# A change to a kernel

A Trainium2 kernel in raw Bass. Each change is traced through the code before it is run; then its result is given, and at the end why.

## The inputs

The reference program's inputs, by name, type and shape:

~~~text
x: float32 [16, 128, 512]
ctx_1024: float32 [16, 128, 256]
fside_BxSx2_0: float32 [16, 128, 2]
L0_xattn_Wq: float32 [512, 512]
L0_xattn_Wkv: float32 [256, 1024]
L0_xattn_Wout: float32 [512, 512]
L0_xattn_bout: float32 [512]
L0_ffn_gate_w: float32 [16, 512]
L0_ffn_bias: float32 [16]
L0_ffn_shared_w1: float32 [352, 512]
L0_ffn_shared_w3: float32 [352, 512]
L0_ffn_shared_w2: float32 [512, 352]
L0_ffn_w1: float32 [16, 352, 512]
L0_ffn_w3: float32 [16, 352, 512]
L0_ffn_w2: float32 [16, 512, 352]
~~~

## The kernel

This version passes the check below. Parts that the changes do not touch are left out, as marked.

~~~python
from contextlib import ExitStack
from math import pi
import concourse.bass as bass
from concourse import mybir
F32 = mybir.dt.float32
F16 = mybir.dt.float16
U32 = mybir.dt.uint32
I32 = mybir.dt.int32
ACT = mybir.ActivationFunctionType
ALU = mybir.AluOpType
AX_X = mybir.AxisListType.X
P = 128
B = 16
DIM, CTX_DIM = 512, 256
KC, KCC = DIM // P, CTX_DIM // P
HEADS, HD = 32, 16
PAIRS = HEADS // 2
STACK = 4 * HD
CH = 4
NCH = HEADS // CH
HALF = HEADS // 2
# ... lines 22 to 28 stand in the diff
W13 = 2 * INNER
ICH = [(0, P), (P, P), (2 * P, INNER - 2 * P)]
T = B * P
GROUPS = B * TOPK
LEAST = (T * TOPK) // (SUB * P)
TILES = LEAST + E - 1
SUBS = SUB * TILES
SHARED = B // SUB
# ... lines 37 to 40 left out
class TileSems:
    def __init__(self, sem):
# ... lines 43 to 46 left out
        self.g_done = sem("g_done")
        self.u_done = sem("u_done")
        self.act_ready = sem("act_ready")
        self.hidden_ready = sem("hidden_ready")
        self.hT_done = sem("hT_done")
# ... lines 52 to 55 left out
def build(nc, x, ctxT, pos, wq, wkv, wo, bout, gateT, gbias, s13, s2, e13, e2, out):
    with ExitStack() as stack:
# ... lines 58 to 62 left out
            return stack.enter_context(nc.semaphore(name))
        xn2_dram = nc.dram_tensor("xn2_dram", [T, 2 * DIM], F16, kind="Internal").ap()
        xn2T_dram = nc.dram_tensor("xn2T_dram", [T, 2 * DIM], F16, kind="Internal").ap()
        stream = sb("stream", [P, B, DIM])
# ... lines 67 to 74 stand in the diff
        gbias_sb = sb("gbias_sb", [P, E])
        pos_sb = sb("pos_sb", [P, B, 2])
        ident = sb("ident", [P, P])
        ident16 = sb("ident16", [P, P], F16)
        before = sb("before", [P, P], F16)
        ones16 = sb("ones16", [P, P], F16)
# ... lines 81 to 94 left out
        used_twice_too = sb("used_twice_too", [P, 10 * DIM])
# ... lines 96 to 109 left out
        logits = sb("logits", [P, B, E])
        score = sb("score", [P, B, E])
# ... lines 112 to 117 left out
        mask16 = sb("mask16", [P, GROUPS, E], F16)
# ... lines 119 to 127 left out
        slot_tile = sb("slot_tile", [P, GROUPS])
        slot_row = sb("slot_row", [P, GROUPS])
        slot_u = sb("slot_u", [P, GROUPS], U32)
        token_no = sb("token_no", [P, GROUPS])
        row_no = sb("row_no", [P, P])
        spare_no = sb("spare_no", [P, SUBS])
        gate_hi = sb("gate_hi", [P, GROUPS], F16)
        gate_lo = sb("gate_lo", [P, GROUPS], F16)
        gate_at = sb("gate_at", [P, SUBS])
        token_at = sb("token_at", [P, SUBS])
# ... lines 138 to 145 stand in the diff
        tile_expert_i = sb("tile_expert_i", [P, TILES], I32)
        tile_new = sb("tile_new", [P, TILES], I32)
        tiles_in_use = sb("tiles_in_use", [P, 1], I32)
        from_rows = sb("from_rows", [P, SUBS], U32)
        to_rows = sb("to_rows", [P, SUBS], U32)
        w13 = sb("w13", [P, 2, KC, W13])
        w2 = sb("w2", [P, 2, len(ICH), DIM])
        wq_in = w13[:, 0].rearrange("p c n -> p (c n)")[:, 0:KC * DIM].rearrange("p (c n) -> p c n", c=KC)
        wkv_in = w13[:, 1].rearrange("p c n -> p (c n)")[:, 0:KCC * 2 * DIM].rearrange("p (c n) -> p c n", c=KCC)
        wo_in = w2[:].rearrange("p b c n -> p (b c n)")[:, 0:KC * DIM].rearrange("p (c n) -> p c n", c=KC)
        from_at = sb("from_at", [P, 2, SUB], U32)
        to_at = sb("to_at", [P, 2, SUB], U32)
        W2N = len(ICH) * DIM
        each = 2 * (KC * W13 + W2N) // 2
        def split_in(words):
# ... lines 161 to 168 stand in the diff
        hidden = sb("hidden", [P, len(ICH) * P])
        hiddenT = sb("hiddenT", [P, 2, len(ICH), P], F16)
        xn2_parts = sb("xn2_parts", [P, 2, 2, DIM], F16)
        p_tr = ps("p_tr", [P, KC, P])
        p_qk = ps("p_qk", [P, DIM])
        p_v = ps("p_v", [P, DIM])
        p_st32 = ps("p_st", [P, 512])
        p_st = p_st32[:].bitcast(F16).rearrange("p (n t) -> p n t", t=P)
        p_sc = [ps(f"p_sc{n}", [P, CH * P]) for n in range(3)]
# ... lines 178 to 188 stand in the diff
        cleared = sem("cleared"); ident_ready = sem("ident_ready"); consts = sem("consts"); zeroed = sem("zeroed")
        trig = sem("trig"); sines = sem("sines"); rot_setup = sem("rot_setup"); tables_ready = sem("tables_ready"); w_bout = sem("w_bout");
        ln1_step = sem("ln1_step"); rstd1_ready = sem("rstd1_ready")
        xnT_done = sem("xnT_done"); xnT_hi = sem("xnT_hi"); xnT_lo = sem("xnT_lo")
        q_done = sem("q_done"); k_done = sem("k_done"); v_done = sem("v_done"); v_ready = sem("v_ready")
# ... lines 194 to 199 left out
        stacked = [sem(f"stacked{g}") for g in range(4)]
        qT_ready = [sem(f"qT_ready{g}") for g in range(2)]; kT_ready = [sem(f"kT_ready{g}") for g in range(2)]
        scored = sem("scored"); max_ready = sem("max_ready")
        negT_done = sem("negT_done"); negT_ready = sem("negT_ready")
        shifted = sem("shifted"); exp_ready = sem("exp_ready")
        pv_done = sem("pv_done"); summed_v_kept = sem("summed_v_kept"); recip_ready = sem("recip_ready")
        spread_done = sem("spread_done"); attn_ready = sem("attn_ready")
# ... lines 207 to 210 left out
        xn2_stored = sem("xn2_stored"); xn2T_stored = sem("xn2T_stored"); gate_done = sem("gate_done"); logits_kept = sem("logits_kept")
        gate_exp = sem("gate_exp"); route = sem("route"); masks_ready = sem("masks_ready")
# ... lines 213 to 218 left out
        hi13 = sem("hi13"); lo13 = sem("lo13")
        hi2 = sem("hi2"); lo2 = sem("lo2")
        sems = TileSems(sem)
# ... lines 222 to 233 left out
        def pipeline(body, eng, first, last, loop_from, loops, ahead=()):
            def step(b, par):
                def on(d, part, *args):
                    if isinstance(b, int) and b + d == 0 and part in ahead:
                        return
                    if not isinstance(b, int) or 0 <= b + d < B:
                        part(b + d, (par + d) % 2, *args)
                body(b, on)
            for b in range(first, loop_from):
                step(b, b % 2)
            with eng.Fori(0, loops) as r:
                for u in range(2):
                    step(r * 2 + (loop_from + u), (loop_from + u) % 2)
            for b in range(loop_from + 2 * loops, last + 1):
                step(b, b % 2)
# ... lines 249 to 251 left out
        def pairs(body, eng, ahead=None, halves=False):
            kinds = ["shared"] * SHARED + ["routed"] * TILES + [None] * 2
            parts = [(u,) for u in range(SUB)] if halves else [()]
# ... lines 255 to 279 left out
            done = SHARED + LEAST - 2
# ... lines 281 to 288 left out
        def _(sp):
# ... lines 290 to 306 left out
            def store_xn2T(b, par):
                sp.wait_ge(xn2T_ready, b + 1)
                if later(b, 1):
                    sp.wait_ge(xn2T_stored, b * 16)
                sp.dma_start(xn2T_dram[bass.ds(b * P, P)], xn2T[:].rearrange("p a c t -> p (a c t)")).then_inc(xn2T_stored, 16)
            def load_ctx(b, half):
                if later(b, 2):
                    sp.wait_ge(ctx_lo, b - 1)
                sp.wait_ge(ctx_loaded, b * 16)
                sp.dma_start(ctx_sb[:, half], ctxT[bass.ds(b, 1)].rearrange("o (c p) t -> p (o c) t", p=P)).then_inc(ctx_loaded, 16)
            def step(b, on):
# ... lines 318 to 324 stand in the diff
            load_ctx(2, 0)
            load_ctx(3, 1)
            sp.wait_ge(w_lo, KCC + 2 * KC)
            sp.dma_start(w13[:, 0], s13.rearrange("(c p) n -> p c n", p=P)).then_inc(w_shared, 16)
            sp.dma_start(w2[:, 0, 0:2, :], s2[0:2 * P].rearrange("(c p) n -> p c n", p=P)).then_inc(w_shared, 16)
            sp.dma_start(w2[0:ICH[2][1], 0, 2, :], s2[2 * P:INNER]).then_inc(w_shared, 16)
            pipeline(step, sp, 0, B, 2, (B - 6) // 2)
            sp.wait_ge(xn2_stored, B * 16 + 16)
            def expert_of(j, kept):
                e = sp.value_load(tile_expert_i[0:1, bass.ds(j - SHARED, 1)], min_val=0, max_val=E - 1)
                new = {"cond": sp.value_load(tile_new[0:1, bass.ds(j - SHARED, 1)], min_val=0, max_val=1)} if kept else {}
                return e, new
            def load_weights(j, par, kept):
                e, new = expert_of(j, kept)
                done = split_no(j - 2) if kept else 1
                sp.wait_ge(lo13, done * KC)
                sp.dma_start(w13[:, par], e13[bass.ds(e, 1)].rearrange("o (c p) n -> p (o c) n", p=P), **new).then_inc(w13_loaded[par], 16)
                sp.wait_ge(lo2, done * len(ICH))
                sp.dma_start(w2[:, par, 0:2, :], e2[bass.ds(e, 1), 0:2 * P].rearrange("o (c p) n -> p (o c) n", p=P), **new).then_inc(w2_loaded[par], 16)
                sp.dma_start(w2[0:ICH[2][1], par, 2, :], e2[bass.ds(e, 1), 2 * P:INNER].rearrange("o p n -> (o p) n"), **new).then_inc(w2_loaded[par], 16)
            FIRST = SHARED // 2
            def ahead(j, par, kinds):
                if kinds[0] == "routed" and kinds[2]:
                    load_weights(j + 2, par, True)
            def pair(j, par, kinds):
                if kinds[0] == "shared":
# ... lines 351 to 353 left out
                    for u in range(SUB):
                        n = j * SUB + u
                        sp.wait_ge(sems.y_ready, n + 1)
# ... lines 357 to 361 left out
        def _(pe):
            def xn_transpose(b, par):
# ... lines 364 to 366 left out
                if later(b, 4):
                    pe.wait_ge(logits_kept, b - 3)
                for c in range(KC):
                    mm = pe.transpose(p_tr[:, c, :], xn[:, c * P:(c + 1) * P], ident[:])
                mm.then_inc(xnT_done, 1)
            PARTS = [(0, 0), (0, 1), (1, 0)]
            def product(to, rows, w, c, last):
                for r_part, w_part in PARTS:
                    mm = pe.matmul(to, rows[:, r_part, c, :], w[:, w_part, c, :],
                                   start=(c == 0 and r_part + w_part == 0), stop=(c == last and r_part == 1))
                return mm
            def project_q(b, par, c):
                if c == 0:
                    pe.wait_ge(xnT_lo, b + 1)
                    pe.wait_ge(turned_k, b * 3 + 3)
                    if not later(b, 1):
                        pe.wait_ge(w_lo, KCC + KC)
                mm = product(p_qk[:], xnT, wq16, c, KC - 1)
                if c == KC - 1:
                    mm.then_inc(q_done, 1)
            def project_k(b, par, c):
# ... lines 388 to 393 left out
                mm = product(p_qk[:], ctx16[:, par], wkv16[:, :, :, 0:DIM], c, KCC - 1)
                if c == KCC - 1:
                    mm.then_inc(k_done, 1)
            def project_v(b, par, c):
# ... lines 398 to 403 left out
                mm = product(p_v[:], ctx16[:, par], wkv16[:, :, :, DIM:2 * DIM], c, KCC - 1)
                if c == KCC - 1:
                    mm.then_inc(v_done, 1)
            def stack_transpose(b, par, g):
# ... lines 408 to 415 left out
                for n in range(8):
                    h = g % 2 * HEADS + 2 * (8 * (g // 2) + n)
                    mm = pe.transpose(p_st[:, n, :], parts[:, h:h + 2, :].rearrange("p h k -> p (h k)"), ident16[:])
                mm.then_inc(stacked[g], 1)
            def scores(b, par, cc):
# ... lines 421 to 427 left out
                for n in range(CH):
                    for a in range(2):
                        rows = slice(a * STACK, (a + 1) * STACK)
                        mm = pe.matmul(p_scored(2 * cc + a)[:, n * P:(n + 1) * P], qT[rows, CH * cc + n, :], kT[rows, CH * cc + n, :], start=True, stop=True)
# ... lines 432 to 436 left out
            def shifted_scores(b, par, cc):
# ... lines 438 to 441 left out
                for n in range(CH):
# ... lines 443 to 445 left out
                    for a in range(2):
                        rows, at = slice(a * STACK, (a + 1) * STACK), a * STACK + CH * cc + n
                        mm = pe.matmul(p_scored(2 * cc + a)[:, n * P:(n + 1) * P], ident16[rows, at:at + 1].broadcast_to([STACK, P]), negmaxT[rows, :], start=False, stop=True)
                mm.then_inc(shifted, 1)
            def weigh_values(b, par, i):
# ... lines 451 to 460 left out
                for c in (2 * i, 2 * i + 1):
# ... lines 462 to 464 left out
                    for n in range(CH):
                        mm = pe.matmul(pv_sum[2 * HD * n:2 * HD * (n + 1), :], sum_row[:, c % 4, :], prob[:, c % RING, n * P:(n + 1) * P],
                                       start=False, stop=(c % 4 == 3), skip_group_check=True)
                mm.then_inc(pv_done, 1)
            def spread_recip(b, par, half):
                pe.wait_ge(recip_ready, b * 2 + half + 1)
                for n in range(2):
                    mm = pe.matmul(p_pv[:, n * P:(n + 1) * P], spread_to[:, n, :], recip[:], start=True, stop=True)
                mm.then_inc(spread_done, 1)
            def project_out(b, par, c):
                if c == 0:
                    pe.wait_ge(attnT_lo, b + 1)
                    if not later(b, 1):
                        pe.wait_ge(w_lo, KCC + 2 * KC)
                    last_v = B if isinstance(b, int) and b + 3 > B else b + 3
                    pe.wait_ge(v_ready, last_v)
                    if isinstance(b, int) and b + 3 > B:
                        pe.wait_ge(ln2_step, b * 5 - 4)
                mm = product(p_v[:], attnT, wo16, c, KC - 1)
                if c == KC - 1:
                    mm.then_inc(wo_done, 1)
            def xn2_transpose(b, par):
                pe.wait_ge(xn2_lo, b + 1)
                last_xn = B if isinstance(b, int) and b + 4 > B else b + 4
                pe.wait_ge(xnT_lo, last_xn)
                if later(b, 1):
                    pe.wait_ge(logits_kept, b)
                for a in range(2):
                    for c in range(KC):
                        mm = pe.transpose(p_xT[:, a, c, :], xn2_parts[:, par, a, c * P:(c + 1) * P], ident16[:])
                mm.then_inc(xn2T_done, 1)
            def gate_logits(b, par):
                pe.wait_ge(xn2T_ready, b + 1)
                if not later(b, 1):
                    pe.wait_ge(gate_parts, 2)
                for c in range(KC):
                    mm = product(p_tr[:, 0, 0:E], xn2T, gate16, c, KC - 1)
                mm.then_inc(gate_done, 1)
            pe.wait_ge(ident_ready, 1)
            xn_transpose(0, 0)
            def step(b, on):
# ... lines 506 to 529 left out
                on(-2, spread_recip, 0)
                on(0, xn_transpose)
                on(-1, stack_transpose, 2)
                on(-1, scores, 0)
                on(-2, weigh_values, 2)
                on(-2, weigh_values, 3)
                on(0, project_v, 0)
# ... lines 537 to 562 stand in the diff
                    mm = pe.transpose(p_hT[:, c * P:(c + 1) * P], hidden[:, c * P:(c + 1) * P], ident[:])
                mm.then_inc(sems.hT_done, 1)
            def down(n, u, j, par, kind):
                pe.wait_ge(sems.hT_hi, n + 1)
                pe.wait_ge(sems.hT_lo, n + 1)
                if later(n, 2):
                    pe.wait_ge(sems.y_ready, n - 1)
                if kind == "routed":
                    pe.wait_ge(lo2, split_no(j) * len(ICH))
                w = split["shared" if kind == "shared" else par][1]
                for c, (i, k) in enumerate(ICH):
                    for h_part, w_part in PARTS:
                        mm = pe.matmul(p_y[u][:], hiddenT[0:k, h_part, c, :], w[0:k, w_part, c, :],
                                       start=(c == 0 and h_part + w_part == 0), stop=(c == len(ICH) - 1 and h_part == 1))
# ... lines 577 to 583 stand in the diff
                              mask16[:, g:g + 1, :].broadcast_to([P, rest, E]),
                              start=False, stop=(g == GROUPS - 2))
                for g in range(GROUPS):
                    mm = pe.matmul(p_total, ones16[:], mask16[:, g, :], start=(g == 0), stop=(g == GROUPS - 1))
                mm.then_inc(counted, 1)
            def place():
                pe.wait_ge(placed, GROUPS // PLACED + 1)
                for g in range(GROUPS):
                    pe.matmul(p_table, row_is[:, g, :], number_at[:, g].rearrange("p k t -> p (k t)"), start=(g == 0), stop=False)
                    mm = pe.matmul(p_table[:, SUBS:2 * SUBS], row_is[:, g, :], gate_lo_at[:, g, :], start=False, stop=(g == GROUPS - 1))
                mm.then_inc(table_made, 1)
# ... lines 595 to 619 stand in the diff
            def xnT_copy(b, par):
                act.wait_ge(xnT_done, b + 1)
                if later(b, 1):
                    act.wait_ge(q_done, b)
                act.copy(xnT[:, 0], p_tr[:]).then_inc(xnT_hi, 1)
            def v_copy(b, par):
                act.wait_ge(v_done, b + 1)
                if later(b, 2):
                    act.wait_ge(pv_done, b * 4 - 4)
                act.activation(v_part[:, par], p_v[:].rearrange("p (m a d) -> p m a d", a=2, d=HD), ACT.Copy, scale=1 / W_SCALE).then_inc(v_ready, 1)
            def q_high(b, par):
                act.wait_ge(q_rot, b + 1)
                if later(b, 1):
                    act.wait_ge(stacked[0], b)
                    act.wait_ge(stacked[2], b)
                act.copy(parts[:, 0:HEADS, 0:HD], rot[:, 0:DIM].rearrange("p (h d) -> p h d", d=HD)).then_inc(q_hi, 1)
            def k_high(b, par):
                act.wait_ge(k_rot, b + 1)
                if later(b, 1):
                    act.wait_ge(stacked[1], b)
                    act.wait_ge(stacked[3], b)
                act.copy(parts[:, HEADS:2 * HEADS, 0:HD], rot[:, DIM:2 * DIM].rearrange("p (h d) -> p h d", d=HD)).then_inc(k_hi, 1)
            def qT_copy(b, par, half):
                act.wait_ge(stacked[2 * half], b + 1)
                if later(b, 1):
                    act.wait_ge(shifted, b * (NCH // 2) - (2 - 2 * half))
                act.copy(qT[:, 8 * half:8 * half + 8, :], p_st[:]).then_inc(qT_ready[half], 1)
            def kT_copy(b, par):
                act.wait_ge(stacked[3], b + 1)
                if later(b, 1):
                    act.wait_ge(shifted, b * (NCH // 2))
                act.copy(kT[:, 8:16, :], p_st[:]).then_inc(kT_ready[1], 1)
            def exp(b, par, c):
                act.wait_ge(shifted, b * (NCH // 2) + (c // 2 + 1))
                if later(b, 1) or c >= RING:
                    act.wait_ge(pv_done, b * 4 + (c // 2 - 1))
                act.activation(prob[:, c % RING, :], p_scored(c)[:], ACT.Exp, scale=SCALE).then_inc(exp_ready, 1)
            def summed_v_copy(b, par, half):
                act.wait_ge(pv_done, b * 4 + (2 * half + 2))
                if later(b, 1):
                    act.wait_ge(attn_ready, b * 2 - 1 + half)
                act.copy(summed_v[:, half], p_pv[:, 0:3 * P]).then_inc(summed_v_kept, 1)
            def attnT_high(b, par):
                act.wait_ge(attn_ready, b * 2 + 2)
# ... lines 664 to 666 left out
            def xn2T_copy(b, par):
                act.wait_ge(xn2T_done, b + 1)
                if later(b, 1):
                    act.wait_ge(gate_done, b)
                    act.wait_ge(xn2T_stored, b * 16)
                act.copy(xn2T[:], p_xT).then_inc(xn2T_ready, 1)
            def xn2_high(b, par):
                act.wait_ge(ln2_step, b * 5 + 5)
                if later(b, 1):
                    act.wait_ge(xn2_stored, b * 16)
                if later(b, 2):
                    act.wait_ge(xn2T_done, b - 1)
                act.copy(xn2_parts[:, par, 0], xn2[:, par]).then_inc(xn2_hi, 1)
            def ctx_high(b, par):
                act.wait_ge(ctx_loaded, b * 16 + 16)
                if later(b, 2):
                    act.wait_ge(k_done, b - 1)
                    act.wait_ge(v_done, b - 1)
                act.copy(ctx16[:, par, 0], ctx_sb[:, par]).then_inc(ctx_hi, 1)
            def weights_high(to, rows, chunks, loaded):
# ... lines 687 to 697 stand in the diff
                act.wait_ge(gate_done, b + 1)
                act.activation(logits[:, bass.ds(b, 1), :], p_tr[:, 0:1, 0:E], ACT.Copy, scale=1 / W_SCALE).then_inc(logits_kept, 1)
            weights_high(wkv16, wkv_in, KCC, w_kv)
            ctx_high(0, 0)
            xnT_copy(0, 0)
            weights_high(wq16, wq_in, KC, w_q)
# ... lines 704 to 707 left out
            def step(b, on):
# ... lines 709 to 716 left out
                on(-3, exp, 4)
                on(-3, summed_v_copy, 0)
                on(-5, keep_logits)
                on(-3, exp, 5)
# ... lines 721 to 730 stand in the diff
                if isinstance(b, int) and b == 1:
                    weights_high(wo16, wo_in, KC, w_o)
# ... lines 733 to 743 stand in the diff
                act.copy(xeT[:, u], p_xT).then_inc(sems.xeT_ready, 1)
            def gate_act(n):
                act.wait_ge(sems.g_done, n + 1)
# ... lines 747 to 752 stand in the diff
                    act.wait_ge(sems.y_done, n)
                act.copy(hiddenT[:, 0], p_hT.rearrange("p (c t) -> p c t", t=P)).then_inc(sems.hT_hi, 1)
            def w13_high(j, par, c):
                if c == 0:
                    if isinstance(j, int) and j == SHARED:
                        act.wait_ge(table_made, 1)
                    act.wait_ge(w13_loaded[par], (j - SHARED - par) * 8 + 16)
                    act.wait_ge(sems.u_done, (j - 1) * SUB)
                act.activation(split[par][0][:, 0, c], w13[:, par, c], ACT.Copy, scale=W_SCALE).then_inc(hi13, 1)
            def w2_high(j, par, c):
                if c == 0:
                    act.wait_ge(w2_loaded[par], (j - SHARED - par) * 16 + 32)
                    act.wait_ge(sems.y_done, (j - 1) * SUB)
                k = ICH[c][1]
# ... lines 767 to 775 stand in the diff
                hT_high(n)
                if split_next:
# ... lines 778 to 783 stand in the diff
                if kinds[1] == "shared":
# ... lines 785 to 796 stand in the diff
                    load_rows(n + 3, 1)
                elif kinds[1]:
                    xeT_copy(n + 3, 1)
            pairs(pair, act)
        @block.vector
        def _(dve):
            def ln(step, per, at, b, rows, stats, mv, rstd_ready, rstd, to, part):
                base = b * per + at
                if part == "stats":
                    dve.bn_stats(stats[:], rows).then_inc(step, 1)
                    dve.wait_ge(step, base + 1)
                    dve.memset(carrier_dve[:], 0.0)
                    dve.bn_aggr(mv[:], stats[:]).then_inc(step, 1)
                    dve.wait_ge(step, base + 2)
                    dve.tensor_scalar(mv[:, 1:2], mv[:, 1:2], EPS, None, ALU.add).then_inc(step, 1)
                else:
                    dve.wait_ge(rstd_ready, b + 1)
                    dve.tensor_scalar(to, rows, mv[:, 0:1], rstd[:, 0:1], ALU.subtract, ALU.mult).then_inc(step, 1)
            def row(b):
                return stream[:, bass.ds(b, 1), :].rearrange("p o d -> p (o d)")
            def ln1_stats(b, par):
# ... lines 818 to 822 left out
            def ln1_norm(b, par):
# ... lines 824 to 826 left out
            def ln2_stats(b, par):
                dve.wait_ge(ln2_step, b * 5 + 1)
                dve.memset(carrier_dve[:], 0.0)
                ln(ln2_step, 5, 1, b, row(b), stats2, mv2, rstd2_ready, rstd2, xn2[:, par, :], "stats")
            def ln2_norm(b, par):
                if later(b, 2):
                    dve.wait_ge(xn2_lo, b - 1)
                ln(ln2_step, 5, 1, b, row(b), stats2, mv2, rstd2_ready, rstd2, xn2[:, par, :], "norm")
            def xnT_low(b, par):
# ... lines 836 to 841 left out
            def residual(b, par):
                dve.wait_ge(wo_done, b + 1)
                dve.wait_ge(bias_added, b + 1)
                dve.scalar_tensor_tensor(row(b), p_v[:], 1 / W_SCALE, row(b), ALU.mult, ALU.add).then_inc(ln2_step, 1)
            def turn(rows, at, b, done, turned, kept):
                dve.wait_ge(done, b + 1)
# ... lines 848 to 850 left out
                dve.tensor_tensor(rot[:, at:at + DIM].rearrange("p (h d) -> p h d", d=HD), rows.rearrange("p (h d) -> p h d", d=HD), cos_b, ALU.mult).then_inc(turned, 1)
# ... lines 852 to 866 left out
            def kT_copy(b, par):
                dve.wait_ge(stacked[1], b + 1)
                if later(b, 1):
                    dve.wait_ge(shifted, b * (NCH // 2) - 2)
                dve.tensor_copy(kT[:, 0:8, :], p_st[:]).then_inc(kT_ready[0], 1)
            def row_max(b, par, c):
                dve.wait_ge(scored, b * (NCH // 2) + (c // 2 + 1))
                if c == 0 and later(b, 1):
                    dve.wait_ge(negT_done, b)
                at = CH * (c // 2)
                dve.tensor_reduce(negmax[:, c % 2, at:at + CH], p_scored(c)[:].rearrange("p (h t) -> p h t", t=P),
                                  AX_X, ALU.max, negate=True).then_inc(max_ready, 1)
            def neg_copy(b, par):
                dve.wait_ge(negT_done, b + 1)
                if later(b, 1):
                    dve.wait_ge(shifted, b * (NCH // 2))
                dve.tensor_copy(negmaxT[:], p_st[:, 0, :]).then_inc(negT_ready, 1)
# ... lines 884 to 888 left out
            def normalise(b, par, half):
# ... lines 890 to 892 left out
                dve.tensor_tensor(attn[:, half], p_pv[:, 0:2 * P], summed_v[:, half, 0:2 * P], ALU.mult).then_inc(attn_ready, 1)
            def w2_low(to, par, c):
                k = ICH[c][1]
                dve.scalar_tensor_tensor(to[1][0:k, 1, c], w2[0:k, par, c], W_SCALE, to[1][0:k, 0, c],
                                         ALU.mult, ALU.subtract).then_inc(lo2, 1)
# ... lines 898 to 908 stand in the diff
            dve.wait_ge(x_early, 16)
            ln1_stats(0, 0)
            ln1_norm(0, 0)
            weights_low(wkv16, wkv_in, KCC, 0)
            xnT_low(0, 0)
            weights_low(wq16, wq_in, KC, KCC)
            dve.memset(negmax[:], 0.0)
            dve.memset(hidden[:], 0.0)
            dve.memset(used_twice_too[:, 0:4 * DIM], 0.0).then_inc(zeroed, 1)
# ... lines 918 to 944 left out
            def step(b, on):
                on(-2, q_turn)
                on(-2, q_sum)
                on(0, ln1_stats)
# ... lines 949 to 958 stand in the diff
                on(-1, xnT_low)
                on(-3, sums_invert, 1)
                on(-2, row_max, 2)
# ... lines 962 to 967 left out
                on(0, ln1_norm)
                on(-2, neg_copy)
                if isinstance(b, int) and b == 1:
                    weights_low(wo16, wo_in, KC, KCC + KC)
# ... lines 972 to 980 stand in the diff
                if later(n, 1):
                    dve.wait_ge(sems.hT_done, n)
                dve.tensor_tensor(hidden[:, 0:INNER], p_u, act_g[:], ALU.mult).then_inc(sems.hidden_ready, 1)
            def hT_low(n):
                dve.wait_ge(sems.hT_hi, n + 1)
                dve.tensor_tensor(hiddenT[:, 1], p_hT.rearrange("p (c t) -> p c t", t=P), hiddenT[:, 0], ALU.subtract).then_inc(sems.hT_lo, 1)
            def y_take(n, u, j, par, kind):
                dve.wait_ge(sems.y_done, n + 1)
                if kind == "shared":
                    if not later(n, 1):
                        dve.wait_ge(out_stored, 16)
                    dve.scalar_tensor_tensor(row(n), p_y[u][:], W_SCALE ** -2, row(n), ALU.mult, ALU.add).then_inc(sems.y_ready, 1)
                else:
                    q = n - B
                    if later(j, SHARED + 2):
# ... lines 996 to 1001 stand in the diff
                steps[0] += 1
                dve.wait_ge(route, steps[0])
            def each_e(row_of_e, n):
                return row_of_e.rearrange("p (o e) -> p o e", o=1).broadcast_to([P, n, E])
            def each_sub(t):
                return t[:].rearrange("p (g o) -> p g o", o=1).broadcast_to([P, GROUPS, SUBS])
            def two_best(batches_of):
# ... lines 1009 to 1011 left out
            def routing_scores():
                dve.wait_ge(gate_exp, 1)
# ... lines 1014 to 1016 left out
            def choose():
# ... lines 1018 to 1020 left out
                dve.tensor_copy(mask16[:], mask[:]).then_inc(masks_ready, 1)
            def pick():
# ... lines 1023 to 1028 left out
            def gates_make():
# ... lines 1030 to 1035 left out
            def tiles_make():
# ... lines 1037 to 1049 left out
                dve.tensor_copy(tiles_in_use[:], tiles_end[:, E - 1:E]).then_inc(experts_known, 1)
            def slots_make():
# ... lines 1052 to 1054 left out
            def slot_parts():
# ... lines 1056 to 1058 left out
            def rows_of(g):
                dve.tensor_tensor(row_is[:, g:g + PLACED], slot_row[:, g:g + PLACED].rearrange("p (g o) -> p g o", o=1).broadcast_to([P, PLACED, P]),
                                  row_no[:].rearrange("p (o t) -> p o t", o=1).broadcast_to([P, PLACED, P]), ALU.is_equal).then_inc(placed, 1)
            def subs_of():
                then(dve.tensor_tensor(in_sub[:], each_sub(slot_tile), tile_no[:].rearrange("p (o t) -> p o t", o=1).broadcast_to([P, GROUPS, SUBS]),
                                       ALU.is_equal))
            def numbers_of():
                then(dve.tensor_tensor(number_at[:, :, 0, :], in_sub[:], each_sub(token_no), ALU.mult))
            def gates_of(part):
                to, of = ((number_at[:, :, 1, :], gate_hi), (gate_lo_at, gate_lo))[part]
# ... lines 1069 to 1071 left out
            def tables():
                dve.wait_ge(table_made, 1)
                then(dve.tensor_scalar(gate_at[:], p_table[:, SUBS:2 * SUBS], W_SCALE ** -3, None, ALU.mult))
                then(dve.scalar_tensor_tensor(token_at[:], p_table[:, 0:SUBS], 0.0, spare_no[:], ALU.is_equal, ALU.mult))
                then(dve.scalar_tensor_tensor(token_at[:], p_table[:, 0:SUBS], float(T), token_at[:], ALU.add, ALU.add))
# ... lines 1077 to 1092 stand in the diff
                    do(*args)
            def w13_next(j, par, chunks):
                for c in chunks:
                    dve.wait_ge(hi13, split_no(j) * KC - (KC - 1 - c))
                    w13_low(split[par], par, c)
            def w2_next(j, par, chunks):
                for c in chunks:
                    dve.wait_ge(hi2, split_no(j) * len(ICH) - (len(ICH) - 1 - c))
                    w2_low(split[par], par, c)
            def pair(j, par, kinds):
# ... lines 1103 to 1108 stand in the diff
                        beside(n, 0)
                    if u == 0 or kinds[1]:
                        hidden_make(n + 1)
                    if kinds[1] == "routed":
                        split_next(j + 1, 1 - par, after_hidden)
                    if kinds[0] == "shared":
                        beside(n, 1)
                    y_take(n, u, j, par, kinds[0])
            pairs(pair, dve)
        @block.gpsimd
        def _(pool):
            def rstd(step, need, to, mv, ready):
                pool.wait_ge(step, need)
# ... lines 1122 to 1142 left out
            pool.memset(before[:], 1.0).then_inc(cleared, 1)
# ... lines 1144 to 1149 left out
            pool.iota(expert_no[:], [[1, E]], base=0, channel_multiplier=0, allow_small_or_imprecise_dtypes=True).then_inc(cleared, 1)
            pool.iota(tile_no[:], [[1, SUBS]], base=0, channel_multiplier=0, allow_small_or_imprecise_dtypes=True).then_inc(cleared, 1)
            pool.iota(spare_no[:], [[0, SUBS]], base=0, channel_multiplier=1, allow_small_or_imprecise_dtypes=True).then_inc(cleared, 1)
# ... lines 1153 to 1193 left out
            def step(b, on):
# ... lines 1195 to 1214 left out
            def ahead(j, par, kinds, u):
# ... lines 1216 to 1268 left out
~~~

## The check

Each version is built for the chip and then run in the instruction-level simulator with its race detector on. The run must end, and the outputs must be finite and agree with the reference within bounds. A version can fail by a data race, a semaphore race, a deadlock, NaN or inf, wrong values, a read of memory that it has not written, or a refusal by the build. The simulator fills memory that was never written with NaN and refuses most reads of bytes that still belong to an earlier tile.

## Change 1, to the kernel above

~~~diff
--- before.py
+++ after.py
@@ -22,7 +22,7 @@
 RING = 4
 PLACED = 8
 SUB = 2
-COUNTED, TABLED = 3, 10
+COUNTED, TABLED = 5, 11
 ROT = HD // 2
 E, TOPK = 16, 2
 INNER = 352
@@ -67,8 +67,8 @@
         used_twice = sb("used_twice", [P, 18 * DIM])
         wq16 = used_twice[:, 0:4 * DIM].bitcast(F16).rearrange("p (a c n) -> p a c n", a=2, c=KC)
         wkv16 = used_twice[:, 4 * DIM:8 * DIM].bitcast(F16).rearrange("p (a c n) -> p a c n", a=2, c=KCC)
-        wo16 = used_twice[:, 8 * DIM:12 * DIM].bitcast(F16).rearrange("p (a c n) -> p a c n", a=2, c=KC)
-        parts = used_twice[:, 12 * DIM:16 * DIM].bitcast(F16).rearrange("p (h k) -> p h k", k=STACK)
+        parts = used_twice[:, 8 * DIM:12 * DIM].bitcast(F16).rearrange("p (h k) -> p h k", k=STACK)
+        wo16 = used_twice[:, 12 * DIM:16 * DIM].bitcast(F16).rearrange("p (a c n) -> p a c n", a=2, c=KC)
         bout_sb = sb("bout_sb", [P, DIM])
         gate_sb = sb("gate_sb", [P, KC, E])
         gate16 = sb("gate16", [P, 2, KC, E], F16)
@@ -138,8 +138,8 @@
         ye = prob[:].rearrange("p r n -> p (r n)").rearrange("p (b u d) -> p b u d", b=2, d=DIM)
         row_is = prob[:].rearrange("p r n -> p (r n)").bitcast(F16).rearrange("p (g t) -> p g t", t=P)
         in_sub = swp[:].bitcast(F16)[:, 0:GROUPS * SUBS].rearrange("p (g t) -> p g t", t=SUBS)
-        number_at = used_twice[:, 0:GROUPS * SUBS].bitcast(F16).rearrange("p (g k t) -> p g k t", k=2, t=SUBS)
-        gate_lo_at = used_twice[:, 4 * DIM:4 * DIM + GROUPS * SUBS // 2].bitcast(F16).rearrange("p (g t) -> p g t", t=SUBS)
+        number_at = used_twice_too[:, 0:GROUPS * SUBS].bitcast(F16).rearrange("p (g k t) -> p g k t", k=2, t=SUBS)
+        gate_lo_at = used_twice_too[:, 4 * DIM:4 * DIM + GROUPS * SUBS // 2].bitcast(F16).rearrange("p (g t) -> p g t", t=SUBS)
         tile_no = sb("tile_no", [P, SUBS])
         tile_cmp = sb("tile_cmp", [P, TILES, E])
         tile_expert = sb("tile_expert", [P, TILES])
@@ -161,8 +161,8 @@
             at = words.bitcast(F16)
             return (at[:, 0:2 * KC * W13].rearrange("p (a c n) -> p a c n", a=2, c=KC),
                     at[:, 2 * KC * W13:].rearrange("p (a c n) -> p a c n", a=2, c=len(ICH)))
-        split = {0: split_in(used_twice[:, 0:each]), 1: split_in(used_twice[:, each:2 * each]),
-                 "shared": split_in(used_twice_too[:, 0:each])}
+        split = {0: split_in(used_twice_too[:, 0:each]), 1: split_in(used_twice[:, each:2 * each]),
+                 "shared": split_in(used_twice[:, 0:each])}
         xe = sb("xe", [P, 2, 2, DIM], F16)
         xeT = sb("xeT", [P, 2, 2, KC, P], F16)
         act_g = sb("act_g", [P, INNER])
@@ -178,11 +178,11 @@
         p_pv = ps("p_pv", [P, 512])
         pv_sum = p_pv[:, 2 * P:3 * P]
         p_xT = p_tr[:].rearrange("p c t -> p (c t)").bitcast(F16).rearrange("p (a c t) -> p a c t", a=2, t=P)
-        p_g, p_u, p_hT = p_qk[:, 0:INNER], p_sc[2][:, 0:INNER], p_v[:, 0:len(ICH) * P]
+        p_g, p_u, p_hT = p_qk[:, 0:INNER], p_st32[:, 0:INNER], p_pv[:, 0:len(ICH) * P]
         p_y = p_sc
-        p_rank = p_st32[:].rearrange("p (g e) -> p g e", e=E)
-        p_total = p_pv[:, 0:E]
-        p_table = p_pv[:, 0:2 * SUBS]
+        p_rank = p_sc[2][:].rearrange("p (g e) -> p g e", e=E)
+        p_total = p_v[:, 0:E]
+        p_table = p_v[:, 0:2 * SUBS]
         w_o = sem("w_o"); w_hi = sem("w_hi"); w_lo = sem("w_lo"); ctx_hi = sem("ctx_hi"); ctx_lo = sem("ctx_lo"); w_q = sem("w_q"); w_kv = sem("w_kv"); w_late = sem("w_late"); w_shared = sem("w_shared")
         x_early = sem("x_early"); x_late = sem("x_late"); pos_loaded = sem("pos_loaded")
         ctx_loaded = sem("ctx_loaded")
@@ -318,7 +318,7 @@
                 on(4, load_ctx)
                 on(-1, store_xn2)
                 on(-1, store_xn2T)
-                if isinstance(b, int) and b == B - 1:
+                if isinstance(b, int) and b == B - 4:
                     sp.wait_ge(xn2T_stored, 2 * 16)
                     for n in range(2):
                         sp.dma_start(xeT[:, n].rearrange("p a c t -> p (a c t)"), xn2T_dram[n * P:(n + 1) * P]).then_inc(sems.xT_loaded[n], 16)
@@ -537,26 +537,28 @@
                 on(-1, stack_transpose, 3)
                 on(-1, scores, 1)
                 on(0, project_v, 1)
-            pipeline(step, pe, 0, B + 3, 6, (B - 6) // 2, ahead=[xn_transpose])
+            pipeline(step, pe, 0, B + 1, 6, (B - 6) // 2, ahead=[xn_transpose])
             def rows_transpose(n, u, j):
                 pe.wait_ge(sems.xe_gathered[u], (j - (SHARED - 1)) * 16)
                 for a in range(2):
                     for c in range(KC):
                         mm = pe.transpose(p_xT[:, a, c, :], xe[:, u, a, c * P:(c + 1) * P], ident16[:])
                 mm.then_inc(sems.xeT_done, 1)
-            def gate_up(n, u, j, par, kind):
+            def rows_by(w, p_out, at, u):
+                for c in range(KC):
+                    for x_part, w_part in PARTS:
+                        mm = pe.matmul(p_out, xeT[:, u, x_part, c, :], w[:, w_part, c, at:at + INNER],
+                                       start=(c == 0 and x_part + w_part == 0), stop=(c == KC - 1 and x_part == 1))
+                return mm
+            def gate(n, u, j, par, kind):
                 if kind == "shared":
                     pe.wait_ge(sems.xT_loaded[u], j * 16 + 16)
                 else:
                     pe.wait_ge(sems.xeT_ready, n - (B - 1))
                     pe.wait_ge(lo13, split_no(j) * KC)
-                w = split["shared" if kind == "shared" else par][0]
-                for p_out, at, done in ((p_g, 0, sems.g_done), (p_u, INNER, sems.u_done)):
-                    for c in range(KC):
-                        for x_part, w_part in PARTS:
-                            mm = pe.matmul(p_out, xeT[:, u, x_part, c, :], w[:, w_part, c, at:at + INNER],
-                                           start=(c == 0 and x_part + w_part == 0), stop=(c == KC - 1 and x_part == 1))
-                    mm.then_inc(done, 1)
+                rows_by(split["shared" if kind == "shared" else par][0], p_g, 0, u).then_inc(sems.g_done, 1)
+            def up(n, u, j, par, kind):
+                rows_by(split["shared" if kind == "shared" else par][0], p_u, INNER, u).then_inc(sems.u_done, 1)
             def hidden_transpose(n):
                 pe.wait_ge(sems.hidden_ready, n + 1)
                 for c in range(len(ICH)):
@@ -577,7 +579,7 @@
                 mm.then_inc(sems.y_done, 1)
             def count():
                 pe.wait_ge(masks_ready, 1)
-                pe.matmul(p_st32[:], before[:], mask16[:].rearrange("p g e -> p (g e)"), start=True, stop=False)
+                pe.matmul(p_sc[2][:], before[:], mask16[:].rearrange("p g e -> p (g e)"), start=True, stop=False)
                 for g in range(GROUPS - 1):
                     rest = GROUPS - 1 - g
                     pe.matmul(p_rank[:, g + 1:GROUPS, :], ones16[:],
@@ -595,25 +597,35 @@
             def pair(j, par, kinds):
                 for u in range(SUB):
                     n = j * SUB + u
+                    following = (n + 1, 1, j, par, kinds[0]) if u == 0 else (n + 1, 0, j + 1, 1 - par, kinds[1])
                     hidden_transpose(n)
-                    if u == 0:
-                        gate_up(n + 1, 1, j, par, kinds[0])
-                    elif kinds[1]:
-                        gate_up(n + 1, 0, j + 1, 1 - par, kinds[1])
+                    if following[-1]:
+                        gate(*following)
+                        if kinds[0] == "shared" and n < 2:
+                            gate_logits(B - 2 + n, n)
+                        up(*following)
                     if kinds[1] == "routed":
                         rows_transpose(n + 2, u, j + 1)
                     down(n, u, j, par, kinds[0])
+                    if kinds[0] == "shared" and n == 0:
+                        xn2_transpose(B - 1, 1)
                     if kinds[0] == "shared":
                         if n == COUNTED:
                             count()
                         if n == TABLED:
                             place()
-            pe.wait_ge(logits_kept, B)
             pe.wait_ge(turned_q, B * 3)
+            pe.wait_ge(lo13, KC)
+            gate(0, 0, 0, 0, "shared")
+            spread_recip(B - 1, 1, 1)
+            pe.wait_ge(negT_ready, B)
+            up(0, 0, 0, 0, "shared")
+            xn2_transpose(B - 2, 0)
+            for c in range(KC):
+                project_out(B - 1, 1, c)
+            pe.wait_ge(attn_ready, B * 2)
             pe.wait_ge(exp_ready, B * NCH)
-            pe.wait_ge(lo13, KC)
             pe.wait_ge(lo2, len(ICH))
-            gate_up(0, 0, 0, 0, "shared")
             pairs(pair, pe)
         @block.scalar
         def _(act):
@@ -687,11 +699,16 @@
                 act.wait_ge(loaded, 16)
                 for c in range(chunks):
                     act.activation(to[:, 0, c], rows[:, c], ACT.Copy, scale=W_SCALE).then_inc(w_hi, 1)
-            def split_shared():
+            def split_shared13():
                 act.wait_ge(w_shared, 3 * 16)
-                act.wait_ge(shifted, B * (NCH // 2))
+                act.wait_ge(q_done, B)
+                act.wait_ge(k_done, B)
+                act.wait_ge(v_done, B)
                 for c in range(KC):
                     act.activation(split["shared"][0][:, 0, c], w13[:, 0, c], ACT.Copy, scale=W_SCALE).then_inc(hi13, 1)
+            def split_shared2():
+                for g in range(4):
+                    act.wait_ge(stacked[g], B)
                 for c, (i, k) in enumerate(ICH):
                     act.activation(split["shared"][1][0:k, 0, c], w2[0:k, 0, c], ACT.Copy, scale=W_SCALE).then_inc(hi2, 1)
             def keep_logits(b, par):
@@ -721,10 +738,14 @@
                 on(-2, qT_copy, 0)
                 on(-3, exp, 6)
                 on(-3, exp, 7)
+                if isinstance(b, int) and b == B + 2:
+                    split_shared2()
                 on(-1, xnT_copy)
                 on(-2, qT_copy, 1)
                 on(-3, summed_v_copy, 1)
                 on(-4, xn2_high)
+                if isinstance(b, int) and b == B + 2:
+                    gate_act(0)
                 on(-1, k_high)
                 on(-2, kT_copy)
                 on(-3, attnT_high)
@@ -733,11 +754,8 @@
                 if isinstance(b, int) and b == 2:
                     act.wait_ge(w_late, 2 * 16)
                     act.activation(gate16[:, 0], gate_sb[:], ACT.Copy, scale=W_SCALE).then_inc(gate_parts, 1)
-                if isinstance(b, int) and b == B + 2:
-                    split_shared()
-            pipeline(step, act, 0, B + 4, 6, (B - 6) // 2, ahead=[ctx_high, xnT_copy])
-            act.wait_ge(logits_kept, B)
-            act.activation(score[:], logits[:], ACT.Exp, scale=-1.0).then_inc(gate_exp, 1)
+                if isinstance(b, int) and b == B + 1:
+                    split_shared13()
             def xeT_copy(n, u):
                 act.wait_ge(sems.xeT_done, n - (B - 1))
                 act.wait_ge(sems.u_done, n - 1)
@@ -747,6 +765,8 @@
                 if later(n, 1):
                     act.wait_ge(sems.hidden_ready, n)
                 act.activation(act_g[:], p_g, ACT.Silu, scale=1 / W_SCALE).then_inc(sems.act_ready, 1)
+            pipeline(step, act, 0, B + 2, 6, (B - 6) // 2, ahead=[ctx_high, xnT_copy])
+            xn2T_copy(B - 2, 0)
             def hT_high(n):
                 act.wait_ge(sems.hT_done, n + 1)
                 if later(n, 1):
@@ -767,9 +787,11 @@
                 act.activation(split[par][1][0:k, 0, c], w2[0:k, par, c], ACT.Copy, scale=W_SCALE).then_inc(hi2, 1)
             def load_rows(n, u):
                 act.wait_ge(sems.u_done, n - 1)
+                act.wait_ge(xn2T_stored, (n + 1) * 16)
                 act.dma_start(xeT[:, u].rearrange("p a c t -> p (a c t)"), xn2T_dram[n * P:(n + 1) * P]).then_inc(sems.xT_loaded[u], 16)
-            act.wait_ge(xn2T_stored, B * 16)
-            gate_act(0)
+            def scores_of_experts():
+                act.wait_ge(logits_kept, B)
+                act.activation(score[:], logits[:], ACT.Exp, scale=-1.0).then_inc(gate_exp, 1)
             def pair(j, par, kinds):
                 n = j * SUB
                 split_next = kinds[1] == "routed"
@@ -778,6 +800,9 @@
                     w13_high(j + 1, 1 - par, 0)
                     w13_high(j + 1, 1 - par, 1)
                 gate_act(n + 1)
+                if kinds[0] == "shared" and n == 0:
+                    keep_logits(B - 2, 0)
+                    xn2_high(B - 1, 1)
                 if split_next:
                     w13_high(j + 1, 1 - par, 2)
                     w13_high(j + 1, 1 - par, 3)
@@ -785,12 +810,17 @@
                     load_rows(n + 2, 0)
                 elif kinds[1]:
                     xeT_copy(n + 2, 0)
+                if kinds[0] == "shared" and n == 0:
+                    xn2T_copy(B - 1, 1)
                 hT_high(n + 1)
                 if split_next:
                     w2_high(j + 1, 1 - par, 0)
                     w2_high(j + 1, 1 - par, 1)
                 if kinds[1]:
                     gate_act(n + 2)
+                if kinds[0] == "shared" and n == 0:
+                    keep_logits(B - 1, 1)
+                    scores_of_experts()
                 if split_next:
                     w2_high(j + 1, 1 - par, 2)
                 if kinds[1] == "shared":
@@ -898,11 +928,12 @@
             def w13_low(to, par, c):
                 dve.scalar_tensor_tensor(to[0][:, 1, c], w13[:, par, c], W_SCALE, to[0][:, 0, c],
                                          ALU.mult, ALU.subtract).then_inc(lo13, 1)
-            def split_shared():
+            def split_shared13(chunks):
                 dve.wait_ge(w_shared, 3 * 16)
-                for c in range(KC):
+                for c in chunks:
                     dve.wait_ge(hi13, c + 1)
                     w13_low(split["shared"], 0, c)
+            def split_shared2():
                 for c in range(len(ICH)):
                     dve.wait_ge(hi2, c + 1)
                     w2_low(split["shared"], 0, c)
@@ -949,10 +980,14 @@
                 on(-4, residual)
                 on(-2, kT_copy)
                 on(-4, ln2_stats)
+                if isinstance(b, int) and b == B + 2:
+                    split_shared13((2, 3))
                 on(-3, sums_invert, 0)
                 on(-1, k_turn)
                 on(-3, normalise, 0)
                 on(-4, ln2_norm)
+                if isinstance(b, int) and b == B + 2:
+                    split_shared2()
                 on(-1, k_sum)
                 on(-2, row_max, 0)
                 on(-2, row_max, 1)
@@ -972,9 +1007,9 @@
                 if isinstance(b, int) and b == 2:
                     dve.wait_ge(gate_parts, 1)
                     dve.scalar_tensor_tensor(gate16[:, 1], gate_sb[:], W_SCALE, gate16[:, 0], ALU.mult, ALU.subtract).then_inc(gate_parts, 1)
-                if isinstance(b, int) and b == B + 2:
-                    split_shared()
-            pipeline(step, dve, 0, B + 3, 6, (B - 6) // 2, ahead=[ln1_stats, ln1_norm, xnT_low])
+                if isinstance(b, int) and b == B + 1:
+                    split_shared13((0, 1))
+            pipeline(step, dve, 0, B + 2, 6, (B - 6) // 2, ahead=[ln1_stats, ln1_norm, xnT_low])
             def hidden_make(n):
                 dve.wait_ge(sems.act_ready, n + 1)
                 dve.wait_ge(sems.u_done, n + 1)
@@ -996,6 +1031,8 @@
                         dve.wait_ge(y_added, (j - (SHARED + 1)) * (SUB * 16))
                     dve.tensor_scalar(ye[:, par, u], p_y[u][:], gate_at[:, bass.ds(q, 1)], None, ALU.mult).then_inc(sems.y_ready, 1)
             hidden_make(0)
+            residual(B - 1, 1)
+            ln2_stats(B - 1, 1)
             steps = [0]
             def then(ins):
                 ins.then_inc(route, 1)
@@ -1077,16 +1114,16 @@
                 dve.tensor_copy(to_rows[:], token_at[:]).then_inc(table_ready, 1)
                 dve.tensor_scalar(from_rows[:], token_at[:], float(T - 1), None, ALU.min).then_inc(table_ready, 1)
             routing_work = {
-                (0, 0): [(routing_scores,)], (0, 1): [(two_best, range(0, 4))],
-                (1, 0): [(two_best, range(4, 9))], (1, 1): [(two_best, range(9, 12))],
-                (2, 0): [(two_best, range(12, 16)), (choose,)], (2, 1): [(pick,)],
-                (3, 0): [(gates_make,)],
-                (4, 0): [(tiles_make,)], (4, 1): [(slots_make,)],
-                (5, 0): [(slot_parts,), (rows_of, 0)], (5, 1): [(rows_of, PLACED)],
-                (6, 0): [(rows_of, 2 * PLACED), (rows_of, 3 * PLACED)], (6, 1): [(subs_of,)],
-                (7, 0): [(numbers_of,)], (7, 1): [(gates_of, 0)],
-                (8, 0): [(gates_of, 1)],
-                (11, 0): [(tables,)],
+                (2, 0): [(routing_scores,)], (2, 1): [(two_best, range(0, 4))],
+                (3, 0): [(two_best, range(4, 9))], (3, 1): [(two_best, range(9, 12))],
+                (4, 0): [(two_best, range(12, 16)), (choose,)], (4, 1): [(pick,)],
+                (5, 0): [(gates_make,)],
+                (6, 0): [(tiles_make,)], (6, 1): [(slots_make,)],
+                (7, 0): [(slot_parts,), (rows_of, 0)], (7, 1): [(rows_of, PLACED)],
+                (8, 0): [(rows_of, 2 * PLACED), (rows_of, 3 * PLACED)], (8, 1): [(subs_of,)],
+                (9, 0): [(numbers_of,)], (9, 1): [(gates_of, 0)],
+                (10, 0): [(gates_of, 1)],
+                (12, 0): [(tables,)],
             }
             def beside(n, part):
                 for do, *args in routing_work.get((n, part), ()):
@@ -1103,6 +1140,8 @@
                 for u, split_next, before_hidden, after_hidden in ((0, w13_next, (0, 1), (2, 3)), (1, w2_next, (0, 1), (2,))):
                     n = j * SUB + u
                     hT_low(n)
+                    if kinds[0] == "shared" and n == 0:
+                        ln2_norm(B - 1, 1)
                     if kinds[1] == "routed":
                         split_next(j + 1, 1 - par, before_hidden)
                     if kinds[0] == "shared":
~~~

### Trace

1. Hunks in order.
 - COUNTED/TABLED go from 3/10 to 5/11.
 - `parts` and `wo16` swap places in `used_twice`; `number_at` and `gate_lo_at` move to `used_twice_too`.
 - `split[0]` moves to `used_twice_too`, and "shared" to `used_twice[0:each]`.
 - PSUM: `p_u` on p_st32, `p_hT` on p_pv, `p_rank` on p_sc[2], `p_total` and `p_table` on p_v.
 - SP loads the first two `xeT` at step B-4.
 - PE pipeline ends at B+1; `gate_up` is split into `gate` and `up`; the batch 14 and 15 tails run by hand.
 - ACT pipeline ends at B+2; the shared split is cut in two; `gate_act(0)` moves inside; `load_rows` gains a wait.
 - DVE pipeline ends at B+2; the tails run by hand; `routing_work` is shifted.

2. Region sizes. KC*W13 + W2N = 4*704 + 3*512 = 4352 words, so `each` is 4352. "shared" holds words 0..4351 of `used_twice`: w13 in 0..2815, w2 in 2816..4351. wq16 is 0..2047, wkv16 2048..4095, parts 4096..6143, wo16 6144..8191. `split[1]` is 4352..8703, inside 9216.

3. Does the w13 split overwrite weights in use? It covers wq16 and the first 768 words of wkv16. ACT waits `q_done, B`, `k_done, B` and `v_done, B`, which the last product of each projection increments. DVE's low halves wait `hi13, c + 1`, downstream of those waits. Closed.

4. Does the w2 split hit `parts`? It covers the rest of wkv16 and words 4096..4351 of parts. ACT waits `stacked[g], B` for all four groups, and `stack_transpose` is the reader. wo16 starts at 6144, so project_out(15), still to come, is untouched. Only `split[1]` overwrites wo16, at j=9. Closed.

5. `number_at` takes GROUPS*SUBS = 32*62 = 1984 words and `gate_lo_at` words 2048..3039, both within `split[0]`. The first write of `split[0]` is w13_high(8), which waits `table_made, 1`, given by place() after its reads. The attention tenants of that region are finished before DVE writes it at n=9, since PE passed `attn_ready` and `exp_ready` before pair 0. Lines 96 to 109 are left out.

6. Loop bounds. For PE, ACT and DVE, 6 + 2*5 = 16, so steps 16 to 18 are static and the tests for B+1 and B+2 are taken. SP loops cover 2..11, so step 12 is static and its wait of 32 follows store_xn2T(11). Each store waits for its predecessor's full count, so `xn2T_stored >= (n + 1) * 16` really means row n has landed. The Trainium skill's page on DMA says only the full increment shows that all data landed; serialised stores keep the counts unambiguous.

7. Tail coverage. DVE printed offset -4 at last step 18 reaches batch 14; residual(15), ln2_stats(15) and ln2_norm(15) follow by hand. ACT keep_logits(-5) reaches 13; 14 and 15 follow. xn2_high(-4) reaches 14; 15 follows. On PE the hand-run calls are spread_recip(15,1), project_out(15), xn2_transpose(14), xn2_transpose(15), gate_logits(14) and gate_logits(15); the matching offsets lie in omitted lines 506 to 529, and a shortening by two steps fits them.

8. PSUM handovers. gate(0) writes p_qk after `turned_q, 48`. up(0) writes p_st after `negT_ready, 16`; the earlier p_st copies gate qT_ready and kT_ready. p_hT in p_pv is first written after `attn_ready, 32`, which both normalise halves raise after reading p_pv. p_y in p_sc[0] and p_sc[1] is first written after `exp_ready, 128`. Could p_rank in p_sc[2] meet an exp read? The same wait precedes it.

9. p_v: project_out(15) waits `ln2_step, b * 5 - 4` = 71, residual(14)'s increment (14*5+1). count() writes p_total there only after masks_ready, which DVE raises long after residual(15). Closed.

10. p_tr: xn2_transpose(14) waits logits_kept 14. gate_logits(14) waits xn2T_ready 15, so ACT's copy has read the bank. xn2_transpose(15) waits logits_kept 15, and gate_logits(15) waits xn2T_ready 16. The removed `pe.wait_ge(logits_kept, B)` also covered rows_transpose at n=14; that is now reached through scores_of_experts (logits_kept 16), gate_exp, DVE and masks_ready.

11. Deadlock, first part. PE gate(0) needs lo13 = 4; DVE gives it in step 18 after hi13 = 4 from ACT's step 17. gate_act(0) in ACT step 18 needs g_done 1, and gate(0) depends on nothing later in ACT. attnT_high(15) follows, then attnT_lo 16 permits project_out(15). xn2_transpose(14) needs xn2_lo 15, whose xn2_high(14) stands before gate_act(0), with ln2_norm(14) in DVE step 18.

12. One suspicion: PE puts xn2_transpose(14) before project_out(15). Pool would block if it held rstd2(15) before xn2_low(14), since rstd2(15) needs residual(15). Lines 1195 to 1214 are left out and unchanged; ACT's xn2_high and DVE's ln2 stages share offset -4, and the printed lines give no such inversion.

13. Deadlock, pair 0. DVE: hidden_make(0) (act_ready 1, u_done 1), residual(15) (wo_done 16, already issued by PE), ln2_stats(15), then hT_low(0). PE: hidden_transpose(0), gate(1), gate_logits(14), up(1), down(0), xn2_transpose(15). ACT: hT_high(0), gate_act(1), keep_logits(14), xn2_high(15). xn2_high(15) needs ln2_step 80, and ln2_norm(15) sits directly after hT_low(0), before hidden_make(1). Next load_rows(2,0), xn2T_copy(15) (xn2T_done 16, xn2T_stored 240), hT_high(1). PE gate_logits(15) comes after gate(2), whose xT_loaded[0] = 32 was issued earlier on ACT. No cycle.

14. Buffer reuse in that pair. xn2T_copy(15) waits gate_done 15 and the store of batch 14. gate(1) overwrites p_g after hidden_ready 1, hence after gate_act(0). hidden_transpose(1) overwrites p_hT after down(0) waited hT_lo 1. ln2_stats(15) rewrites mv2 only behind ln2_step 76, past norm(14)'s 75. load_rows(2,0) waits u_done 1, after which gate(0) and up(0) no longer read xeT[:,0].

15. Routing order. gate_exp comes at the end of ACT's pair 0; routing_scores now starts at (2,0). choose at (4,0) precedes count at n=5, tiles_make is at (6,0); gates_of(1) at (10,0), place at n=11, tables at (12,0). rows_transpose starts in pair 7, n=14, so tables still lead the gather. Every producer precedes its consumer.

16. Names. gate_act is now defined before ACT's `pipeline` call; `split_shared2` exists on both engines; shared `n` is static, and `n < 2` is evaluated only for "shared".

17. Weighing. Nothing printed fails. The riskiest new access is the shared w2 split over parts, closed by `act.wait_ge(stacked[g], B)`. What remains is Pool's unseen order in step 12. The forecast is a pass.

Verdict before the run: it passes the check (chance of passing: 77 in 100).

### Result

The version passed the check.

## Why change 1 passed

A near version failed with a data race:

~~~text
PsumBankConflict: PSUM bank conflict (core 0): DVE READ(p_st) and the earlier PE WRITE(p_st) both use PSUM bank 3, partitions 0-31, and nothing orders them: the earlier instruction is PE instruction #4353 and engine DVE is only synchronized with PE instructions through #4343.
Prior Instruction I-3569 :  PE Matmult wait:S[masks_ready]>=1 out=[dt.float32@p_st_set:[[512, 128], [1, 512]]] in=[dt.float16@mask16_set:[[512, 128], [1, 512]], dt.float16@before_set:[[128, 128], [1, 128]]] start_tensor_calc=True stop_tensor_calc=False tile_size=(128, 128) tile_position=(0, 0) 
[cut]
~~~

From that version to this one:

~~~diff
--- before.py
+++ after.py
@@ -580,5 +580,5 @@
             def count():
                 pe.wait_ge(masks_ready, 1)
-                pe.matmul(p_st32[:], before[:], mask16[:].rearrange("p g e -> p (g e)"), start=True, stop=False)
+                pe.matmul(p_sc[2][:], before[:], mask16[:].rearrange("p g e -> p (g e)"), start=True, stop=False)
                 for g in range(GROUPS - 1):
                     rest = GROUPS - 1 - g
~~~

The change moves `p_u` to `p_st32[:, 0:INNER]`, so the bank where count() once put its ranks now carries every up product. count() runs at n = 5, after up(6) and down(5). down(5) waits for hT_lo 6, which DVE raises before its hidden_make(6) read of `p_u`, and `masks_ready` comes from choose in slot (4, 0). Neither wait follows that read.

The line that keeps it right is `pe.matmul(p_sc[2][:], before[:], ...)`. It matches `p_rank = p_sc[2][:]`. `p_y[u]` uses only p_sc[0] and p_sc[1], and PE passed `pe.wait_ge(exp_ready, B * NCH)`, 128, before the pairs.

The near version differs only there. Its message names that matmul by `wait:S[masks_ready]>=1` and `p_st_set`, against a DVE read of p_st, bank 3. The read is likely hidden_make(6); the printed part does not name it. By the code, its ranks would also accumulate in a p_sc[2] that no start matmul of count() had opened; not run.

The rule is in the message: two engines in one bank and partitions need an order. The Trainium skill's PSUM page states the same for the chip.

The trace in hindsight. The forecast was right. Step 8 decided it only in part: it cleared p_sc[2] against exp with 128, but never set the count() matmul against the new `p_u` in p_st, where the near version broke. Step 1 lists `p_rank` but omits that matmul's hunk.

Step 6, "steps 16 to 18 are static", is false for PE: its last step is B + 1 = 17. Step 15, "gate_exp comes at the end of ACT's pair 0", is false: `load_rows(n + 3, 1)` follows it.

Step 7 rested on left-out PE offsets, step 5 on unprinted tenants of `used_twice_too`, and step 12 on unprinted Pool order. The pass settles these doubts for the simulator.

To carry over. When a change moves PSUM views between banks, list every instruction that names the old bank directly, not only through the moved view, and check each against the bank's new readers on other engines.
